# A change to a kernel

A Trainium2 kernel in raw Bass. Each change is traced through the code before it is run; then its result is given, and at the end why.

## The inputs

From the reference program:

~~~python
kernel_name = 'mk_recurrent_d2_jaxref_r8_71ac75'
~~~

The reference program's inputs, by name, type and shape:

~~~text
L0_attn_x: float32 [4, 1024, 128]
L0_attn_W_in: float32 [128, 512]
L0_attn_conv_w: float32 [256, 4]
L0_attn_conv_b: float32 [256]
L0_attn_W_x: float32 [256, 96]
L0_attn_W_dt: float32 [64, 256]
L0_attn_b_dt: float32 [256]
L0_attn_A_log: float32 [256, 16]
L0_attn_D_param: float32 [256]
L0_attn_W_out: float32 [256, 128]
L0_ffn_gate_w: float32 [8, 128]
L0_ffn_w1: float32 [8, 128, 352]
L0_ffn_w2: float32 [8, 352, 128]
L0_ffn_w3: float32 [8, 128, 352]
L0_ffn_sw1: float32 [128, 192]
L0_ffn_sw2: float32 [192, 128]
L0_ffn_sw3: float32 [128, 192]
L1_attn_queries: float32 [4, 32, 128]
L1_attn_combiners: float32 [4, 128, 32]
L1_ffn_gate_w: float32 [8, 128]
L1_ffn_w_gate: float32 [8, 128, 176]
L1_ffn_w_up: float32 [8, 128, 176]
L1_ffn_w_down: float32 [8, 176, 128]
L1_ffn_sw_gate: float32 [128, 176]
L1_ffn_sw_up: float32 [128, 176]
L1_ffn_sw_down: float32 [176, 128]
L1_ffn_shared_gate_w: float32 [1, 128]
~~~

## The kernel

This version passes the check below. Parts that the changes do not touch are left out, as marked.

~~~python
from contextlib import ExitStack
import concourse.bass as bass
from concourse import mybir
F32 = mybir.dt.float32
U32 = mybir.dt.uint32
ALU = mybir.AluOpType
ACT = mybir.ActivationFunctionType
AX = mybir.AxisListType.X
P = 128
NB, L = 4, 1024
CT = L // P
HALF = 512
CH = NB * L // HALF
HT = HALF // P
NS = 16
DI = 256
DK = DI // P
R = 64
NE = 8
TOPK = 2
H0, S0, H1 = 352, 192, 176
HID = {(0, "routed"): H0, (0, "shared"): S0, (1, "routed"): H1, (1, "shared"): H1}
TILES = (TOPK * L + NE * (P - 1)) // P
YROWS = (TILES + CT) * P
GB = 2
NG = NS // GB
EPS = 1e-5
STEPS = CH * NS
def chunks(width):
    return [min(P, width - a) for a in range(0, width, P)]
def make_plan():
    extras = {}
    def at(step, *stage):
        extras.setdefault(step, []).append(stage)
    avail = {}
    def front(l, b, s, per_step):
        at(s, "norm", l, b)
        at(s + 1, "xT", l, b, 0)
        at(s + 1, "xT", l, b, 1)
        at(s + 1, "logits", l, b)
        at(s + 2, "top", l, b)
        at(s + 3, "route", l, b)
        at(s + 3, "rank", l, b)
        at(s + 4, "slots", l, b)
        for i in range(TOPK * CT):
            at(s + 4 + i // per_step, "scatter", l, b, i)
        if l == 1:
            at(s + 3, "gram", b)
            at(s + 4, "mixmat", b)
            at(s + 5, "attn", b, 0)
            at(s + 6, "attn", b, 1)
        avail[l, b, "shared"] = s + 2
        avail[l, b, "routed"] = s + 5 + TOPK * CT // per_step
    def mixer_front(q, s):
        for k in range(DK):
            at(s, "xs", q, k)
        at(s + 1, "conv", q, 0)
        at(s + 2, "conv", q, 1)
        at(s + 3, "xc", q)
        at(s + 4, "dbl", q)
        at(s + 5, "ct", q)
        at(s + 6, "dtr", q)
        at(s + 7, "soft", q)
        at(s + 8, "dt", q)
    for q in range(1, CH):
        mixer_front(q, 16 * (q - 1) + 5)
    for q in range(CH):
        at(16 * q + 13, "z", q, 0)
        at(16 * q + 14, "z", q, 1)
    for b in range(1, NB):
        at(32 * (b - 1) + 1, "xload", b)
        front(0, b, 32 * (b - 1) + 1, 3)
    avail[0, 0, "shared"] = avail[0, 0, "routed"] = 0
    for b in range(NB):
        s = 32 * (b + 1)
        at(s, "fetch", 0, b)
        at(s + 1, "combine", 0, b)
        front(1, b, s + (12 if b < NB - 2 else 2), 3 if b < NB - 1 else 8)
    order = [(l, b, kind, i) for l in range(2) for b in range(NB)
             for kind, count in (("shared", CT), ("routed", TILES)) for i in range(count)]
    todo = {0: [j for j in order if j[0] == 0], 1: [j for j in order if j[0] == 1]}
    lanes = {0: [], 1: []}
    starts = {}
    last = {}
# ... lines 85 to 101 left out
    end = step
    for b in range(NB):
        s0 = 32 * (b + 1) - 8
        assert s0 > last[0, b] + 1
        for i in range(TOPK * CT):
            at(s0 + i // 3, "gather", 0, b, i)
        s1 = max(last[1, b] + 3, 32 * min(b + 3, NB) + 1)
        if s1 > STEPS - 24:
            s1 = max(s1, STEPS + 8 + 4 * b)
        per = 3 if s1 < STEPS else 8
        at(s1, "fetch", 1, b)
        for i in range(TOPK * CT):
            at(s1 + i // per, "gather", 1, b, i)
        at(s1 + 15 // per + 1, "combine", 1, b)
    plan = [("xload", 0), ("norm", 0, 0), ("xT", 0, 0, 0), ("xT", 0, 0, 1), ("xs", 0, 0), ("xs", 0, 1),
            ("logits", 0, 0), ("conv", 0, 0), ("conv", 0, 1), ("top", 0, 0), ("xc", 0), ("dbl", 0), ("ct", 0), ("dtr", 0),
            ("route", 0, 0), ("rank", 0, 0), ("soft", 0), ("slots", 0, 0), ("dt", 0)]
    plan += [("scatter", 0, 0, i) for i in range(TOPK * CT)]
    plan += [("decay", 0)]
    running, waiting = [None, None], [None, None]
    fetched, tiled = [0, 0], [0, 0]
    def slot(lane, new, step):
        cur, out = running[lane], waiting[lane]
        if new is None and cur is None and out is None:
# ... lines 126 to 161 left out
def program(nc, T, out):
    plan, lanes = make_plan()
    use, flip_use = {}, {}
    def takes(*key):
        use[key] = len(use) + 1
    fronts, combos = [], []
    for it in plan:
        if it[0] in ("xT", "logits", "rank", "xs", "dbl", "ct", "z", "mix_out", "gram", "attn"):
            takes(*it)
        elif it[0] == "mixmat":
            takes("pm", it[1])
            takes("wm", it[1])
        elif it[0] == "dtr":
            takes("dtr", it[1], 0)
            takes("dtr", it[1], 1)
        elif it[0] == "flip":
            takes(*it)
            if it[2] is not None:
                flip_use[it[1], it[2]] = len(use)
        if it[0] == "norm":
            fronts.append(it[1:])
        if it[0] == "combine":
            combos.append(it[1:])
    front_no = {f: n + 1 for n, f in enumerate(fronts)}
    combo_no = {f: n for n, f in enumerate(combos)}
    gram_no = {f[1]: n + 1 for n, f in enumerate(f for f in fronts if f[0] == 1)}
    routed_before = {i: [sum(j[2] == "routed" for j in lanes[i][:k]) for k in range(len(lanes[i]) + 1)] for i in lanes}
    ends = {(i, j[:2]): k + 1 for i in lanes for k, j in enumerate(lanes[i])}
    mix_stores = [it for it in plan if it[0] in ("mix_out", "attn")]
# ... lines 191 to 195 left out
    with ExitStack() as ctx:
        def sb(name, shape, dt=F32):
            return ctx.enter_context(nc.sbuf_tensor(name, shape, dt))
        def ps(name, shape):
            return ctx.enter_context(nc.psum_tensor(name, shape, F32))
        def sem(name):
            return ctx.enter_context(nc.semaphore(name))
# ... lines 203 to 210 left out
        w_dt = sb("w_dt", [R, DI])
# ... lines 212 to 214 left out
        bdt = sb("bdt", [P, DK])
# ... lines 216 to 220 left out
        NCONST = 3 * P + NE + NE * CT + TILES + NE
        const = sb("const", [P, NCONST])
        ident, before, ones = (const[:, k * P:(k + 1) * P] for k in range(3))
# ... lines 224 to 240 left out
        top = sb("top", [P, CT, 8])
# ... lines 242 to 253 left out
        wts = [[sb(f"wts{l}{b}", [P, CT, TOPK]) for b in range(NB)] for l in range(2)]
        slots = [[sb(f"slots{l}{b}", [P, CT, TOPK], U32) for b in range(NB)] for l in range(2)]
        expert = [[sb(f"expert{l}{b}", [P, TILES], U32) for b in range(NB)] for l in range(2)]
        sg = sb("sg", [P, NB, CT])
        bd = sb("bd", [P, P])
        pm = sb("pm", [P, P])
        bdw = sb("bdw", [P, P])
        gy = sb("gy", [P, TOPK, CT, P])
        so = sb("so", [P, CT, P])
        sr = sb("sr", [P, CT, P])
        xr = sb("xr", [P, CT, P])
        s_st = sb("s_st", [P, HT, P])
        xs = sb("xs", [P, DK, HALF + 3])
        ca = sb("ca", [P, DK, HALF])
        v = sb("v", [P, DK, HALF])
        dbl = sb("dbl", [R + NS, HALF])
        zs = sb("zs", [P, DK, HALF])
        xc = [sb(f"xc{i}", [P, DK, HALF]) for i in range(2)]
        dt = [sb(f"dt{i}", [P, DK, HALF]) for i in range(2)]
        dtx = [sb(f"dtx{i}", [P, DK, HALF]) for i in range(2)]
        ct = sb("ct", [P, 2, HT, NS])
        bcb = sb("bcb", [P, 2, GB, HALF])
# ... lines 276 to 280 left out
        LW, YR = [H0, H1], 4
# ... lines 282 to 287 left out
        def dram(name, shape):
            return nc.dram_tensor(name, shape, F32, kind="Internal").ap()
        b_rows = [dram(f"b_rows{q}", (NS, HALF)) for q in range(CH)]
# ... lines 291 to 299 left out
        pM = ps("pM", [P, 512])
        bank, tile_bank = [pG, p1], [pU, p1]
        TA = 2 * H1
        YA = 3 * P
        mix_loaded, exp_loaded, zeroed, zero_tile = sem("mix_loaded"), sem("exp_loaded"), sem("zeroed"), sem("zero_tile")
        psum_cleared, scaled, decay_exp, prepared = sem("psum_cleared"), sem("scaled"), sem("decay_exp"), sem("prepared")
        bank_full, bank_read = sem("bank_full"), sem("bank_read")
# ... lines 307 to 312 left out
        halo_ready, conv_ready, thc_ready, xc_ready = sem("halo_ready"), sem("conv_ready"), sem("thc_ready"), sem("xc_ready")
        rows_stored, act_chain, ln_ready, dt_ready, dtx_ready = (
            sem("rows_stored"), sem("act_chain"), sem("ln_ready"), sem("dt_ready"), sem("dtx_ready"))
        b_loaded = [sem("b_loaded0"), sem("b_loaded1")]
        tz_ready, y_ready, accT_full = sem("tz_ready"), sem("y_ready"), sem("accT_full")
        decay_ready, dBx_ready, h_ready, hflip_full, sum_done, carried = (
            sem("decay_ready"), sem("dBx_ready"), sem("h_ready"), sem("hflip_full"), sem("sum_done"), sem("carried"))
        mixed_stored, gathered, fetched, combined, mid_stored, out_stored = (
            sem("mixed_stored"), [sem("gathered0"), sem("gathered1")], sem("fetched"), sem("combined"), sem("mid_stored"),
            sem("out_stored"))
        sum_ready, tg_ready = sem("sum_ready"), sem("tg_ready")
# ... lines 324 to 356 left out
            (w2b[0:48, 0:NE, 1, :], v2[:, 128:176, :].rearrange("e h d -> h e d")),
            (w2b[:, NE, 0, :], T["L1_ffn_sw_down"][0:128, :]), (w2b[0:48, NE, 1, :], T["L1_ffn_sw_down"][128:176, :]),
        ]
        by_tile = "(c p) d -> p c d"
        @block.sync
        def _(sp):
            def b_group(G):
                q, g = divmod(G, NG)
                if G % NG == 0:
                    sp.wait_ge(rows_stored, 16 * (q + 1))
                if G >= 2:
                    sp.wait_ge(dBx_ready, GB * (G - 1))
                src = b_rows[q][g * GB:(g + 1) * GB, :].rearrange("(o n) t -> o n t", o=1)
                sp.dma_start(bcb[:, G % 2, :, :], src.broadcast_to([P, GB, HALF])).then_inc(b_loaded[G % 2], 16)
            for kind, *a in plan:
                if kind == "xload":
                    b, = a
                    if b:
                        sp.wait_ge(xn_ready, front_no[0, b - 1])
                    sp.dma_start(x[:], T["L0_attn_x"][b].rearrange(by_tile, p=P)).then_inc(x_in, 16)
                    if b == 0:
                        for dst, src in mix_loads:
                            sp.dma_start(dst, src).then_inc(mix_loaded, 16)
                        sp.wait_ge(zero_tile, 1)
                        for l in range(2):
                            for i in range(2):
                                rows = rows_in[l][i].rearrange(by_tile, p=P)
                                for c in range(0, TILES, CT):
                                    n = min(CT, TILES - c)
                                    sp.dma_start(rows[:, c:c + n, :], gy[:, 0, 0:n, :]).then_inc(zeroed, 16)
                            if l == 0:
                                for dst, src in exp_loads:
                                    sp.dma_start(dst, src).then_inc(exp_loaded, 16)
                elif kind == "dbl":
                    q, = a
                    sp.wait_ge(bank_read, use["dbl", q])
                    sp.dma_start(b_rows[q], dbl[R:R + NS, :]).then_inc(rows_stored, 16)
                    if q == 0:
                        b_group(0)
                elif kind == "scan":
                    N, = a
                    if N % GB == 0 and N // GB + 1 < CH * NG:
                        b_group(N // GB + 1)
                elif kind == "tile":
                    i, k = a
                    l, b, what, t = lanes[i][k]
                    if what == "routed":
                        m = routed_before[i][k]
                        if m >= 4:
                            sp.wait_ge(tile_full[i], m - 3)
                        sp.wait_ge(scattered[l][b % 2], 16 * TOPK * CT * (b // 2 + 1))
                        sp.dma_start(xg[i][:, m % 4, :], rows_in[l][b % 2][t * P:(t + 1) * P, :]).then_inc(tile_in[i][m % 4], 16)
                elif kind == "flip" and a[2] is not None:
                    i, _, k = a
                    l, b, what, t = lanes[i][k]
                    sp.wait_ge(bank_read, use[(kind, *a)])
                    r = t if what == "routed" else TILES + t
                    sp.dma_start(rows_out[l][b][r * P:(r + 1) * P, :], yj[i][:, k % YR, :]).then_inc(out_rows[i][k % YR], 16)
                elif kind in ("mix_out", "attn"):
                    it = (kind, *a)
                    l, b, m = (0, a[0] // 2, a[0] % 2) if kind == "mix_out" else (1, a[0], a[1])
                    sp.wait_ge(bank_read, use[it])
                    sp.dma_start(mixed[l][b][m * HALF:(m + 1) * HALF, :].rearrange(by_tile, p=P), s_st[:]
                                 ).then_inc(mixed_stored, 16)
                elif kind == "fetch":
                    l, b = a
                    n = combo_no[l, b]
                    if n:
                        pl, pb = combos[n - 1]
                        sp.wait_ge(combined, n)
                        if pl == 0:
                            sp.wait_ge(xn_ready, front_no[1, pb])
# ... lines 429 to 431 left out
                    for i in range(2):
                        if (i, (l, b)) in ends:
                            for r in range(min(YR, ends[i, (l, b)])):
                                sp.wait_ge(out_rows[i][r], 16 * ((ends[i, (l, b)] - r + YR - 1) // YR))
                    sp.dma_start(so[:], rows_out[l][b][TILES * P:, :].rearrange(by_tile, p=P)).then_inc(fetched, 16)
                    src = T["L0_attn_x"][b] if l == 0 else mid[b]
                    sp.dma_start(xr[:], src.rearrange(by_tile, p=P)).then_inc(fetched, 16)
                    final = mix_no[("mix_out", 2 * b + 1) if l == 0 else ("attn", b, 1)]
                    sp.wait_ge(mixed_stored, 16 * (final + 1))
                    sp.dma_start(sr[:], mixed[l][b].rearrange(by_tile, p=P)).then_inc(fetched, 16)
                elif kind == "combine":
                    l, b = a
                    sp.wait_ge(combined, combo_no[l, b] + 1)
                    if l == 0:
                        sp.dma_start(mid[b].rearrange(by_tile, p=P), xr[:]).then_inc(mid_stored, 16)
                    else:
                        sp.dma_start(out[b].rearrange(by_tile, p=P), xr[:]).then_inc(out_stored, 16)
            sp.wait_ge(out_stored, 16 * NB)
        @block.gpsimd
        def _(pool):
            for kind, *a in plan:
                if kind == "norm":
                    F = front_no[tuple(a)]
                    if F == 1:
                        pool.wait_ge(mix_loaded, 16 * len(mix_loads))
                    pool.wait_ge(stats_ready, F)
                    if F > 1:
                        pool.wait_ge(xn_ready, F - 1)
                    pool.tensor_scalar(vpe[:], mv[:, :, 1], EPS, None, ALU.add).then_inc(ve_ready, 1)
                    pool.wait_ge(ve_ready, F)
                    pool.tensor_tensor(rstd[:], vpe[:], mhalf, ALU.pow).then_inc(rstd_ready, 1)
                elif kind == "scatter":
                    l, b, i = a
                    c, k = divmod(i, TOPK)
                    if i == 0:
                        pool.wait_ge(slots_ready, front_no[l, b])
                        if b < 2:
                            pool.wait_ge(zeroed, 16 * 4 * ((TILES + CT - 1) // CT))
                        else:
                            for lane in range(2):
                                if (lane, (l, b - 2)) in ends:
                                    pool.wait_ge(tile_full[lane], routed_before[lane][ends[lane, (l, b - 2)]])
                    pool.indirect_dma_start(rows_in[l][b % 2], bass.IndirectOffsetOnAxis(ap=slots[l][b][:, c, k:k + 1], axis=0),
                                            xn[:, c, :], None).then_inc(scattered[l][b % 2], 16)
                elif kind == "gather":
                    l, b, i = a
                    c, k = divmod(i, TOPK)
                    n = combo_no[l, b]
                    if i == 0:
                        for lane in range(2):
                            if (lane, (l, b)) in ends:
                                for r in range(min(YR, ends[lane, (l, b)])):
                                    pool.wait_ge(out_rows[lane][r], 16 * ((ends[lane, (l, b)] - r + YR - 1) // YR))
                        if n:
                            pool.wait_ge(combined, n)
                    pool.indirect_dma_start(gy[:, k, c, :], None, rows_out[l][b],
                                            bass.IndirectOffsetOnAxis(ap=slots[l][b][:, c, k:k + 1], axis=0)
                                            ).then_inc(gathered[n % 2], 16)
                elif kind == "scan":
                    N, = a
                    q, n = divmod(N, NS)
                    G = N // GB
                    if n == 0:
                        pool.wait_ge(dtx_ready, q + 1)
                    if N % GB == 0:
                        pool.wait_ge(b_loaded[G % 2], 16 * (G // 2 + 1))
                    if N >= 2:
                        pool.wait_ge(h_ready, 2 * (N - 1))
                    row = bcb[:, G % 2, N % GB:N % GB + 1, :].broadcast_to([P, DK, HALF])
                    pool.tensor_tensor(dBx[:, N % 2], dtx[q % 2][:], row, ALU.mult).then_inc(dBx_ready, 1)
        @block.tensor
        def _(pe):
            mm = pe.matmul
            def take(*key):
                if use[key] > 1:
                    pe.wait_ge(bank_read, use[key] - 1)
            expert_reg = [[pe.alloc_register(f"expert{i}{j}") for j in range(4)] for i in range(2)]
            expert_of = [[None] * 4, [None] * 4]
            for kind, *a in plan:
# ... lines 511 to 513 left out
                elif kind == "xT":
                    l, b, m = a
                    pe.wait_ge(xn_ready, front_no[l, b])
                    take(*("xT", *a))
                    for c in range(4):
                        last = pe.transpose(pM[:, c * P:(c + 1) * P], xn[:, 4 * m + c, :], ident)
                    last.then_inc(bank_full, 1)
                elif kind == "logits":
                    l, b = a
                    take("logits", l, b)
                    for c in range(CT):
                        last = mm(pM[:, 16 * c:16 * c + NE + l], xnT[l][b % 2][:, c * P:(c + 1) * P], gate[l][:], start=True, stop=True)
                    last.then_inc(bank_full, 1)
                elif kind == "rank":
                    l, b = a
                    pe.wait_ge(picked_ready, front_no[l, b])
                    take("rank", l, b)
                    flat = picked[:].rearrange("p c e -> p (c e)")
# ... lines 532 to 535 left out
                    for c in range(CT):
                        last = mm(pM[:, CT * NE:(CT + 1) * NE], ones, picked[:, c, :], start=(c == 0), stop=(c == CT - 1))
                    last.then_inc(bank_full, 1)
                elif kind == "gram":
                    take("gram", a[0])
                    for c in range(CT):
                        last = mm(pM[:, 0:P], xn[:, c, :], xn[:, c, :], start=(c == 0), stop=(c == CT - 1))
                    last.then_inc(bank_full, 1)
                elif kind == "mixmat":
                    take("pm", a[0])
                    mm(pM[:, 0:P], bd[:], combi[:], start=True, stop=True).then_inc(bank_full, 1)
                    take("wm", a[0])
                    mm(pM[:, 0:P], queryT[:], pm[:], start=True, stop=True).then_inc(bank_full, 1)
                elif kind == "attn":
                    b, m = a
                    take("attn", b, m)
                    for c in range(4):
                        last = mm(pM[:, c * P:(c + 1) * P], xnT[1][0][:, (4 * m + c) * P:(4 * m + c + 1) * P], bdw[:], start=True, stop=True)
                    last.then_inc(bank_full, 1)
                elif kind in ("xs", "z"):
                    q, k = a
                    take(kind, q, k)
                    w = w_in[:, ((kind == "z") * DK + k) * P:((kind == "z") * DK + k + 1) * P]
                    mm(pM[:], w, xnT[0][q // 2 % 2][:, q % 2 * HALF:(q % 2 + 1) * HALF], start=True, stop=True).then_inc(bank_full, 1)
                elif kind == "dbl":
                    q, = a
                    pe.wait_ge(xc_ready, q + 1)
                    take("dbl", q)
                    for k in range(DK):
                        last = mm(pM[0:R + NS, :], w_x[:, k, 0:R + NS], xc[q % 2][:, k, :], start=(k == 0), stop=(k == DK - 1))
                    last.then_inc(bank_full, 1)
                elif kind == "ct":
                    q, = a
                    take("ct", q)
                    for c in range(HT):
                        for k in range(DK):
                            last = mm(pM[:, c * NS:(c + 1) * NS], xc[q % 2][:, k, c * P:(c + 1) * P], w_x[:, k, R + NS:],
                                      start=(k == 0), stop=(k == DK - 1))
                    last.then_inc(bank_full, 1)
                elif kind == "dtr":
                    q, = a
                    for k in range(DK):
                        take("dtr", q, k)
                        mm(pM[:], w_dt[:, k * P:(k + 1) * P], dbl[0:R, :], start=True, stop=True).then_inc(bank_full, 1)
                elif kind == "hflip":
                    N, = a
                    q, n = divmod(N, NS)
                    pe.wait_ge(h_ready, 2 * (N + 1))
                    if n == 0 and q:
                        pe.wait_ge(y_ready, q)
                    for half in range(2):
                        if N:
                            pe.wait_ge(sum_done, 2 * (N - 1) + half + 1)
                        for c in range(2):
                            for k in range(DK):
# ... lines 591 to 593 left out
                elif kind == "mix_out":
                    q, = a
                    pe.wait_ge(sum_done, 2 * NS * (q + 1))
                    for k in range(DK):
                        for c in range(HT):
                            last = pe.transpose(pH[:, k, c * P:(c + 1) * P], acc[:, c, k * P:(k + 1) * P], ident)
                    last.then_inc(accT_full, 1)
                    pe.wait_ge(y_ready, q + 1)
                    take("mix_out", q)
                    for c in range(HT):
                        for k in range(DK):
                            last = mm(pM[:, c * P:(c + 1) * P], y[:, k, c * P:(c + 1) * P], w_out[:, k, :],
                                      start=(k == 0), stop=(k == DK - 1))
                    last.then_inc(bank_full, 1)
                elif kind == "up":
                    i, k, first, ahead = a
# ... lines 610 to 613 left out
                    def transpose_tile(j):
                        l, b, what, t = lanes[i][j]
                        m = routed_before[i][j]
                        pe.wait_ge(tile_in[i][m % 4], 16 * (m // 4 + 1))
                        pe.transpose(tile_bank[i][:, TA:TA + P], xg[i][:, m % 4, :], ident).then_inc(tile_full[i], 1)
                        pe.wait_ge(slots_ready, front_no[l, b])
                        pe.reg_load(expert_reg[i][j % 4], expert[l][b][0:1, t:t + 1])
                        expert_of[i][j % 4] = pe.snap(expert_reg[i][j % 4], min_val=0, max_val=NE - 1)
# ... lines 622 to 640 left out
                elif kind == "flip":
# ... lines 642 to 648 left out
                    if before_k is not None:
# ... lines 650 to 656 left out
                        for m, wd in enumerate(ks):
                            last = mm(pM[:, YA:YA + P], hT[i][0:wd, m * P:(m + 1) * P], w[0:wd, m, :],
                                      start=(m == 0), stop=(m == len(ks) - 1))
                    last.then_inc(bank_full, 1)
        @block.scalar
        def _(act):
            A = act.activation
            def decay(N):
                q, n = divmod(N, NS)
                if n == 0:
                    act.wait_ge(dt_ready, q + 1)
                for k in range(DK):
                    if N:
                        act.wait_ge(h_ready, 2 * (N - 1) + k + 1)
                    A(pA[:, k, :], dt[q % 2][:, k, :], ACT.Exp, scale=am[:, k, n:n + 1]).then_inc(decay_ready, 1)
            for kind, *a in plan:
                if kind == "xload" and a[0] == 0:
                    act.wait_ge(mix_loaded, 16 * len(mix_loads))
                    A(am[:], am[:], ACT.Exp).then_inc(decay_exp, 1)
                    act.wait_ge(prepared, 1)
                elif kind == "xT":
                    l, b, m = a
                    act.wait_ge(bank_full, use["xT", l, b, m])
                    A(xnT[l][b % 2][:, m * 512:(m + 1) * 512], pM[:], ACT.Copy).then_inc(bank_read, 1)
                elif kind == "logits":
                    l, b = a
                    act.wait_ge(bank_full, use["logits", l, b])
                    if front_no[l, b] > 1:
                        act.wait_ge(zl_ready, front_no[l, b] - 1)
                    A(lg[:, :, 0:NE + l], pM[:, 0:16 * CT].rearrange("p (c e) -> p c e", e=16)[:, :, 0:NE + l], ACT.Copy
                      ).then_inc(bank_read, 1)
                elif kind == "rank":
                    l, b = a
                    act.wait_ge(bank_full, use["rank", l, b])
                    A(rk[:].rearrange("p c e -> p (c e)"), pM[:, 0:(CT + 1) * NE], ACT.Copy).then_inc(bank_read, 1)
                elif kind == "gram":
                    b, = a
                    act.wait_ge(bank_full, use["gram", b])
                    for c in range(4):
                        r = slice(32 * c, 32 * c + 32)
                        last = A(bd[r, r], pM[r, r], ACT.Copy)
                    last.then_inc(bank_read, 1)
                elif kind == "top":
                    l, b = a
                    F = front_no[l, b]
                    act.wait_ge(zl_ready, F)
                    A(el[:], zl[:], ACT.Exp).then_inc(el_ready, 1)
                    if l == 1:
                        A(sg[:, b, :], lg[:, :, NE], ACT.Tanh, scale=0.5).then_inc(sg_ready, 1)
                elif kind == "mixmat":
                    b, = a
                    act.wait_ge(bank_full, use["pm", b])
                    A(pm[:], pM[:, 0:P], ACT.Copy).then_inc(bank_read, 1)
                    act.wait_ge(bank_full, use["wm", b])
                    for c in range(4):
                        r = slice(32 * c, 32 * c + 32)
                        last = A(bdw[r, r], pM[r, r], ACT.Copy)
                    last.then_inc(bank_read, 1)
                elif kind in ("attn", "mix_out"):
                    it = (kind, *a)
                    act.wait_ge(bank_full, use[it])
                    if mix_no[it]:
                        act.wait_ge(mixed_stored, 16 * mix_no[it])
                    A(s_st[:].rearrange("p c d -> p (c d)"), pM[:], ACT.Copy).then_inc(bank_read, 1)
                elif kind == "xs":
                    q, k = a
                    act.wait_ge(halo_ready, q + 1)
                    act.wait_ge(bank_full, use["xs", q, k])
                    A(xs[:, k, 3:3 + HALF], pM[:], ACT.Copy).then_inc(bank_read, 1)
                elif kind == "xc":
                    q, = a
# ... lines 728 to 731 left out
                elif kind == "dbl":
                    q, = a
                    act.wait_ge(bank_full, use["dbl", q])
                    if q:
                        act.wait_ge(rows_stored, 16 * q)
                    A(dbl[:], pM[0:R + NS, :], ACT.Copy).then_inc(bank_read, 1)
                elif kind == "ct":
                    q, = a
                    act.wait_ge(bank_full, use["ct", q])
                    A(ct[:, q % 2, :, :].rearrange("p c n -> p (c n)"), pM[:, 0:HT * NS], ACT.Copy).then_inc(bank_read, 1)
                elif kind == "dtr":
                    q, = a
                    act.wait_ge(xc_ready, q + 1)
                    for k in range(DK):
                        act.wait_ge(bank_full, use["dtr", q, k])
                        A(v[:, k, :], pM[:], ACT.Identity, bias=bdt[:, k:k + 1]).then_inc(bank_read, 1)
                elif kind == "soft":
                    q, = a
                    act.wait_ge(bank_read, use["dtr", q, 1])
                    A(ca[:], v[:], ACT.Abs).then_inc(act_chain, 1)
                    act.wait_ge(act_chain, 2 * q + 1)
                    A(ca[:], ca[:], ACT.Exp, scale=-1.0).then_inc(act_chain, 1)
                    act.wait_ge(act_chain, 2 * q + 2)
                    A(dt[q % 2][:], ca[:], ACT.Ln, bias=1.0).then_inc(ln_ready, 1)
                elif kind == "z":
                    q, k = a
                    act.wait_ge(bank_full, use["z", q, k])
                    if q:
                        act.wait_ge(y_ready, q)
                    A(zs[:, k, :], pM[:], ACT.Tanh, scale=0.5).then_inc(tz_ready, 1)
                elif kind == "decay":
                    act.wait_ge(prepared, 2)
                    decay(0)
                elif kind == "scan":
                    N, = a
                    q, n = divmod(N, NS)
                    if N + 1 < STEPS:
                        decay(N + 1)
                    if q % 2 == 0:
                        act.wait_ge(h_ready, 2 * N + 2)
                        A(carry[:, :, n], h[:, N % 2, :, HALF - 1], ACT.Copy).then_inc(carried, 1)
                elif kind == "up":
                    i, k, first, ahead = a
                    l, b, what, t = lanes[i][k]
                    hid = HID[l, what]
                    def copy_tile(j):
                        act.wait_ge(tile_full[i], routed_before[i][j] + 1)
                        A(xgT[i][:], tile_bank[i][:, TA:TA + P], ACT.Copy).then_inc(tile_copied[i], 1)
# ... lines 780 to 789 left out
                elif kind == "flip":
                    i, k, before_k = a
                    act.wait_ge(bank_full, use[("flip", *a)])
                    if before_k is not None:
                        if before_k >= YR:
                            act.wait_ge(out_rows[i][before_k % YR], 16 * (before_k // YR))
                        last = A(yj[i][:, before_k % YR, :], pM[:, YA:YA + P], ACT.Copy)
                    if k is not None:
                        w = P * len(chunks(HID[lanes[i][k][0], lanes[i][k][2]]))
                        last = A(hT[i][:, 0:w], pM[:, 0:w], ACT.Copy)
                    last.then_inc(bank_read, 1)
                elif kind == "combine":
                    l, b = a
                    n = combo_no[l, b]
                    act.wait_ge(sum_ready, n + 1)
                    A(gy[:, 1], gy[:, 0], ACT.Tanh, scale=0.5).then_inc(tg_ready, 1)
        @block.vector
        def _(dve):
            cnt = [0]
            def link(ins):
                cnt[0] += 1
                ins.then_inc(dve_chain, 1)
                dve.wait_ge(dve_chain, cnt[0])
            def per_token(ap, n):
                return ap.rearrange("p (c o) -> p c o", o=1).broadcast_to([P, CT, n])
            dve.memset(gy[:, 0], 0.0).then_inc(zero_tile, 1)
            for t in (pA, pH, pG, pU, p1, pM):
                dve.memset(t[:], 0.0)
# ... lines 818 to 826 left out
            for kind, *a in plan:
                if kind == "norm":
                    l, b = a
                    F = front_no[l, b]
# ... lines 831 to 851 left out
                elif kind == "route":
                    l, b = a
                    F = front_no[l, b]
# ... lines 855 to 938 left out
                elif kind == "scan":
                    N, = a
# ... lines 941 to 951 left out
                elif kind == "sum":
                    N, = a
# ... lines 954 to 972 left out
                elif kind == "mix_out":
# ... lines 974 to 978 left out
                    link(last)
                    dve.wait_ge(bank_read, use["z", q, 1])
                    dve.scalar_tensor_tensor(out=y[:], in0=y[:], scalar=0.5, in1=zs[:], op0=ALU.mult, op1=ALU.mult).then_inc(y_ready, 1)
                elif kind == "tile":
# ... lines 983 to 987 left out
                elif kind == "gate":
# ... lines 989 to 993 left out
                    if k >= 2:
                        dve.wait_ge(bank_full, flip_use[i, k - 2])
                    dve.scalar_tensor_tensor(out=hj[i][:, k % 2, 0:hid], in0=tj[i][:, 0:hid], scalar=1.0, in1=bank[i][:, 0:hid],
                                             op0=ALU.add, op1=ALU.mult).then_inc(a_ready[i], 1)
                    dve.wait_ge(a_ready[i], k + 1)
                    if 2 * hid > 512:
                        dve.wait_ge(gu_full[i], k + 1)
                        if k in tile_ahead:
                            dve.wait_ge(tile_copied[i], tile_ahead[k])
                    dve.tensor_tensor(hj[i][:, k % 2, 0:hid], hj[i][:, k % 2, 0:hid], up, ALU.mult).then_inc(hj_ready[i], 1)
                elif kind == "combine":
                    l, b = a
                    n = combo_no[l, b]
                    dve.wait_ge(gathered[n % 2], 16 * TOPK * CT * (n // 2 + 1))
                    dve.wait_ge(fetched, 48 * (n + 1))
                    for k in range(TOPK):
                        last = dve.tensor_tensor(gy[:, k], gy[:, k], wts[l][b][:, :, k:k + 1].broadcast_to([P, CT, P]), ALU.mult)
                    link(last)
                    if l == 1:
                        link(dve.tensor_tensor(so[:], so[:], per_token(sg[:, b, :], P), ALU.mult))
                    link(dve.tensor_tensor(gy[:, 0], gy[:, 0], gy[:, 1], ALU.add))
                    dve.tensor_tensor(gy[:, 0], gy[:, 0], so[:], ALU.add).then_inc(sum_ready, 1)
                    dve.wait_ge(tg_ready, n + 1)
                    link(dve.scalar_tensor_tensor(out=gy[:, 0], in0=gy[:, 1], scalar=1.0, in1=gy[:, 0], op0=ALU.add, op1=ALU.mult))
                    link(dve.tensor_tensor(gy[:, 0], gy[:, 0], sr[:], ALU.mult))
                    dve.scalar_tensor_tensor(out=xr[:], in0=gy[:, 0], scalar=0.5, in1=xr[:], op0=ALU.mult, op1=ALU.add).then_inc(combined, 1)
                    dve.wait_ge(combined, n + 1)
def kernel(**inputs):
    import numpy as np
    import concourse.bacc as bacc
    from concourse.bass_utils import run_bass_kernel_spmd
    def half(a):
        return np.ascontiguousarray(np.asarray(a).reshape(DK, P).T)
    nc = bacc.Bacc("TRN2", target_bir_lowering=False, num_devices=1)
    arrays = {n: np.ascontiguousarray(inputs[n]) for n in (
        "L0_attn_x", "L0_attn_W_in", "L0_attn_conv_w", "L0_attn_W_x", "L0_attn_W_dt", "L0_attn_A_log", "L0_attn_W_out",
        "L0_ffn_w1", "L0_ffn_w2", "L0_ffn_w3", "L0_ffn_sw1", "L0_ffn_sw2", "L0_ffn_sw3", "L1_ffn_w_gate", "L1_ffn_w_up",
        "L1_ffn_w_down", "L1_ffn_sw_gate", "L1_ffn_sw_up", "L1_ffn_sw_down")}
    arrays["conv_b"], arrays["b_dt"], arrays["D_param"] = (half(inputs["L0_attn_" + n]) for n in ("conv_b", "b_dt", "D_param"))
    arrays["gate0T"] = np.ascontiguousarray(np.asarray(inputs["L0_ffn_gate_w"]).T)
    arrays["gate1T"] = np.ascontiguousarray(
        np.concatenate([np.asarray(inputs["L1_ffn_gate_w"]), np.asarray(inputs["L1_ffn_shared_gate_w"])]).T)
    arrays["combi"] = np.ascontiguousarray(np.asarray(inputs["L1_attn_combiners"]).transpose(1, 0, 2).reshape(P, P))
    arrays["queryT"] = np.ascontiguousarray(np.asarray(inputs["L1_attn_queries"]).transpose(2, 0, 1).reshape(P, P))
    row = np.ones((P, 1), np.float32)
    arrays["const"] = np.ascontiguousarray(np.concatenate([
        np.eye(P), np.triu(np.ones((P, P)), 1), np.ones((P, P)), row * np.arange(NE), row * np.tile(P * np.arange(CT), NE),
        row * np.arange(TILES), row * np.full(NE, -0.5)], axis=1).astype(np.float32))
    T = {n: nc.dram_tensor(f"in_{n}", a.shape, mybir.dt.from_np(a.dtype), kind="ExternalInput").ap() for n, a in arrays.items()}
    out = nc.dram_tensor("out_0", (NB, L, P), F32, kind="ExternalOutput").ap()
    program(nc, T, out)
    r = run_bass_kernel_spmd(nc, [{f"in_{n}": a for n, a in arrays.items()}], core_ids=[0])
    return r.results[0]["out_0"]
~~~

## The check

Each version is built for the chip and then run in the instruction-level simulator with its race detector on. The run must end, and the outputs must be finite and agree with the reference within bounds. A version can fail by a data race, a semaphore race, a deadlock, NaN or inf, wrong values, a read of memory that it has not written, or a refusal by the build. The simulator fills memory that was never written with NaN and refuses most reads of bytes that still belong to an earlier tile. The race detector takes semaphore waits and drains, with what follows from them, as order. Queue order serves between TensorE's matmuls and transposes, except in the row-tile case below; on another engine it does not order a compute instruction's write after an earlier compute instruction's read, whatever the distance. It also counts as data races, when nothing orders them, two engines on one PSUM bank and 32-partition quadrant, reads included; two matmuls from different row tiles of one tiling mode into one bank and quadrant; and two Pool instructions in which different Q7 cores both read or both write the same 16 partitions, the cores being counted from each operand's start partition. A wait on an engine's compute instruction covers its earlier compute instructions. Most reads of SBUF or PSUM bytes last written under another tensor's name are refused, padding included.

## Change 1, to the kernel above

~~~diff
--- before.py
+++ after.py
@@ -36,46 +36,49 @@
     def front(l, b, s, per_step):
         at(s, "norm", l, b)
         at(s + 1, "xT", l, b, 0)
-        at(s + 1, "xT", l, b, 1)
-        at(s + 1, "logits", l, b)
-        at(s + 2, "top", l, b)
-        at(s + 3, "route", l, b)
-        at(s + 3, "rank", l, b)
-        at(s + 4, "slots", l, b)
+        at(s + 2, "xT", l, b, 1)
+        at(s + 3, "logits", l, b)
+        at(s + 4, "top", l, b)
+        at(s + 5, "route", l, b)
+        at(s + 5, "rank", l, b)
+        at(s + 6, "slots", l, b)
         for i in range(TOPK * CT):
-            at(s + 4 + i // per_step, "scatter", l, b, i)
+            at(s + 6 + i // per_step, "scatter", l, b, i)
         if l == 1:
-            at(s + 3, "gram", b)
-            at(s + 4, "mixmat", b)
-            at(s + 5, "attn", b, 0)
-            at(s + 6, "attn", b, 1)
-        avail[l, b, "shared"] = s + 2
-        avail[l, b, "routed"] = s + 5 + TOPK * CT // per_step
+            at(s + 1, "gram", b)
+            at(s + 2, "pm", b)
+            at(s + 3, "wm", b)
+            at(s + 4, "attn", b, 0)
+            at(s + 5, "attn", b, 1)
+        avail[l, b, "shared"] = s + 3
+        avail[l, b, "routed"] = s + 7 + TOPK * CT // per_step
     def mixer_front(q, s):
-        for k in range(DK):
-            at(s, "xs", q, k)
-        at(s + 1, "conv", q, 0)
-        at(s + 2, "conv", q, 1)
-        at(s + 3, "xc", q)
-        at(s + 4, "dbl", q)
-        at(s + 5, "ct", q)
-        at(s + 6, "dtr", q)
-        at(s + 7, "soft", q)
-        at(s + 8, "dt", q)
+        at(s, "xs", q, 0)
+        at(s + 1, "xs", q, 1)
+        at(s + 2, "conv", q, 0)
+        at(s + 3, "conv", q, 1)
+        at(s + 4, "xc", q)
+        at(s + 5, "dbl", q)
+        at(s + 6, "ct", q)
+        at(s + 6, "dtr", q, 0)
+        at(s + 7, "dtr", q, 1)
+        at(s + 8, "soft", q)
+        at(s + 9, "dt", q)
     for q in range(1, CH):
         mixer_front(q, 16 * (q - 1) + 5)
     for q in range(CH):
-        at(16 * q + 13, "z", q, 0)
-        at(16 * q + 14, "z", q, 1)
+        at(16 * q + 2, "z", q, 0)
+        at(16 * q + 4, "z", q, 1)
     for b in range(1, NB):
-        at(32 * (b - 1) + 1, "xload", b)
+        at(max(0, 32 * (b - 1) - 6), "xload", b)
         front(0, b, 32 * (b - 1) + 1, 3)
     avail[0, 0, "shared"] = avail[0, 0, "routed"] = 0
     for b in range(NB):
         s = 32 * (b + 1)
         at(s, "fetch", 0, b)
-        at(s + 1, "combine", 0, b)
-        front(1, b, s + (12 if b < NB - 2 else 2), 3 if b < NB - 1 else 8)
+        for part in range(3):
+            at(s + 1 + part, "combine", 0, b, part)
+        front(1, b, s + (13 if b < NB - 2 else 4), 3 if b < NB - 1 else 8)
     order = [(l, b, kind, i) for l in range(2) for b in range(NB)
              for kind, count in (("shared", CT), ("routed", TILES)) for i in range(count)]
     todo = {0: [j for j in order if j[0] == 0], 1: [j for j in order if j[0] == 1]}
@@ -105,16 +108,17 @@
         assert s0 > last[0, b] + 1
         for i in range(TOPK * CT):
             at(s0 + i // 3, "gather", 0, b, i)
-        s1 = max(last[1, b] + 3, 32 * min(b + 3, NB) + 1)
+        s1 = max(last[1, b] + 3, 32 * min(b + 3, NB) + 5)
         if s1 > STEPS - 24:
             s1 = max(s1, STEPS + 8 + 4 * b)
         per = 3 if s1 < STEPS else 8
         at(s1, "fetch", 1, b)
         for i in range(TOPK * CT):
             at(s1 + i // per, "gather", 1, b, i)
-        at(s1 + 15 // per + 1, "combine", 1, b)
+        for part in range(3):
+            at(s1 + 15 // per + 1 + part, "combine", 1, b, part)
     plan = [("xload", 0), ("norm", 0, 0), ("xT", 0, 0, 0), ("xT", 0, 0, 1), ("xs", 0, 0), ("xs", 0, 1),
-            ("logits", 0, 0), ("conv", 0, 0), ("conv", 0, 1), ("top", 0, 0), ("xc", 0), ("dbl", 0), ("ct", 0), ("dtr", 0),
+            ("logits", 0, 0), ("conv", 0, 0), ("conv", 0, 1), ("top", 0, 0), ("xc", 0), ("dbl", 0), ("ct", 0), ("dtr", 0, 0), ("dtr", 0, 1),
             ("route", 0, 0), ("rank", 0, 0), ("soft", 0), ("slots", 0, 0), ("dt", 0)]
     plan += [("scatter", 0, 0, i) for i in range(TOPK * CT)]
     plan += [("decay", 0)]
@@ -166,22 +170,16 @@
         use[key] = len(use) + 1
     fronts, combos = [], []
     for it in plan:
-        if it[0] in ("xT", "logits", "rank", "xs", "dbl", "ct", "z", "mix_out", "gram", "attn"):
+        if it[0] in ("xT", "logits", "rank", "xs", "dbl", "ct", "dtr", "z", "mix_out", "gram", "pm", "wm", "attn"):
             takes(*it)
-        elif it[0] == "mixmat":
-            takes("pm", it[1])
-            takes("wm", it[1])
-        elif it[0] == "dtr":
-            takes("dtr", it[1], 0)
-            takes("dtr", it[1], 1)
         elif it[0] == "flip":
             takes(*it)
             if it[2] is not None:
                 flip_use[it[1], it[2]] = len(use)
         if it[0] == "norm":
             fronts.append(it[1:])
-        if it[0] == "combine":
-            combos.append(it[1:])
+        if it[0] == "combine" and it[3] == 0:
+            combos.append(it[1:3])
     front_no = {f: n + 1 for n, f in enumerate(fronts)}
     combo_no = {f: n for n, f in enumerate(combos)}
     gram_no = {f[1]: n + 1 for n, f in enumerate(f for f in fronts if f[0] == 1)}
@@ -360,14 +358,6 @@
         by_tile = "(c p) d -> p c d"
         @block.sync
         def _(sp):
-            def b_group(G):
-                q, g = divmod(G, NG)
-                if G % NG == 0:
-                    sp.wait_ge(rows_stored, 16 * (q + 1))
-                if G >= 2:
-                    sp.wait_ge(dBx_ready, GB * (G - 1))
-                src = b_rows[q][g * GB:(g + 1) * GB, :].rearrange("(o n) t -> o n t", o=1)
-                sp.dma_start(bcb[:, G % 2, :, :], src.broadcast_to([P, GB, HALF])).then_inc(b_loaded[G % 2], 16)
             for kind, *a in plan:
                 if kind == "xload":
                     b, = a
@@ -391,12 +381,6 @@
                     q, = a
                     sp.wait_ge(bank_read, use["dbl", q])
                     sp.dma_start(b_rows[q], dbl[R:R + NS, :]).then_inc(rows_stored, 16)
-                    if q == 0:
-                        b_group(0)
-                elif kind == "scan":
-                    N, = a
-                    if N % GB == 0 and N // GB + 1 < CH * NG:
-                        b_group(N // GB + 1)
                 elif kind == "tile":
                     i, k = a
                     l, b, what, t = lanes[i][k]
@@ -439,8 +423,8 @@
                     final = mix_no[("mix_out", 2 * b + 1) if l == 0 else ("attn", b, 1)]
                     sp.wait_ge(mixed_stored, 16 * (final + 1))
                     sp.dma_start(sr[:], mixed[l][b].rearrange(by_tile, p=P)).then_inc(fetched, 16)
-                elif kind == "combine":
-                    l, b = a
+                elif kind == "combine" and a[2] == 2:
+                    l, b = a[:2]
                     sp.wait_ge(combined, combo_no[l, b] + 1)
                     if l == 0:
                         sp.dma_start(mid[b].rearrange(by_tile, p=P), xr[:]).then_inc(mid_stored, 16)
@@ -541,9 +525,10 @@
                     for c in range(CT):
                         last = mm(pM[:, 0:P], xn[:, c, :], xn[:, c, :], start=(c == 0), stop=(c == CT - 1))
                     last.then_inc(bank_full, 1)
-                elif kind == "mixmat":
+                elif kind == "pm":
                     take("pm", a[0])
                     mm(pM[:, 0:P], bd[:], combi[:], start=True, stop=True).then_inc(bank_full, 1)
+                elif kind == "wm":
                     take("wm", a[0])
                     mm(pM[:, 0:P], queryT[:], pm[:], start=True, stop=True).then_inc(bank_full, 1)
                 elif kind == "attn":
@@ -573,10 +558,11 @@
                                       start=(k == 0), stop=(k == DK - 1))
                     last.then_inc(bank_full, 1)
                 elif kind == "dtr":
-                    q, = a
-                    for k in range(DK):
-                        take("dtr", q, k)
-                        mm(pM[:], w_dt[:, k * P:(k + 1) * P], dbl[0:R, :], start=True, stop=True).then_inc(bank_full, 1)
+                    q, k = a
+                    if k == 0:
+                        pe.wait_ge(bank_read, use["dbl", q])
+                    take("dtr", q, k)
+                    mm(pM[:], w_dt[:, k * P:(k + 1) * P], dbl[0:R, :], start=True, stop=True).then_inc(bank_full, 1)
                 elif kind == "hflip":
                     N, = a
                     q, n = divmod(N, NS)
@@ -669,6 +655,14 @@
                     if N:
                         act.wait_ge(h_ready, 2 * (N - 1) + k + 1)
                     A(pA[:, k, :], dt[q % 2][:, k, :], ACT.Exp, scale=am[:, k, n:n + 1]).then_inc(decay_ready, 1)
+            def b_group(G):
+                q, g = divmod(G, NG)
+                if g == 0:
+                    act.wait_ge(rows_stored, 16 * (q + 1))
+                if G >= 2:
+                    act.wait_ge(dBx_ready, GB * (G - 1))
+                src = b_rows[q][g * GB:(g + 1) * GB, :].rearrange("(o n) t -> o n t", o=1)
+                act.dma_start(bcb[:, G % 2, :, :], src.broadcast_to([P, GB, HALF])).then_inc(b_loaded[G % 2], 16)
             for kind, *a in plan:
                 if kind == "xload" and a[0] == 0:
                     act.wait_ge(mix_loaded, 16 * len(mix_loads))
@@ -703,10 +697,12 @@
                     A(el[:], zl[:], ACT.Exp).then_inc(el_ready, 1)
                     if l == 1:
                         A(sg[:, b, :], lg[:, :, NE], ACT.Tanh, scale=0.5).then_inc(sg_ready, 1)
-                elif kind == "mixmat":
+                elif kind == "pm":
                     b, = a
                     act.wait_ge(bank_full, use["pm", b])
                     A(pm[:], pM[:, 0:P], ACT.Copy).then_inc(bank_read, 1)
+                elif kind == "wm":
+                    b, = a
                     act.wait_ge(bank_full, use["wm", b])
                     for c in range(4):
                         r = slice(32 * c, 32 * c + 32)
@@ -740,11 +736,11 @@
                     act.wait_ge(bank_full, use["ct", q])
                     A(ct[:, q % 2, :, :].rearrange("p c n -> p (c n)"), pM[:, 0:HT * NS], ACT.Copy).then_inc(bank_read, 1)
                 elif kind == "dtr":
-                    q, = a
-                    act.wait_ge(xc_ready, q + 1)
-                    for k in range(DK):
-                        act.wait_ge(bank_full, use["dtr", q, k])
-                        A(v[:, k, :], pM[:], ACT.Identity, bias=bdt[:, k:k + 1]).then_inc(bank_read, 1)
+                    q, k = a
+                    if k == 0:
+                        act.wait_ge(xc_ready, q + 1)
+                    act.wait_ge(bank_full, use["dtr", q, k])
+                    A(v[:, k, :], pM[:], ACT.Identity, bias=bdt[:, k:k + 1]).then_inc(bank_read, 1)
                 elif kind == "soft":
                     q, = a
                     act.wait_ge(bank_read, use["dtr", q, 1])
@@ -760,6 +756,7 @@
                         act.wait_ge(y_ready, q)
                     A(zs[:, k, :], pM[:], ACT.Tanh, scale=0.5).then_inc(tz_ready, 1)
                 elif kind == "decay":
+                    b_group(0)
                     act.wait_ge(prepared, 2)
                     decay(0)
                 elif kind == "scan":
@@ -767,6 +764,8 @@
                     q, n = divmod(N, NS)
                     if N + 1 < STEPS:
                         decay(N + 1)
+                    if N % GB == 0 and N // GB + 1 < CH * NG:
+                        b_group(N // GB + 1)
                     if q % 2 == 0:
                         act.wait_ge(h_ready, 2 * N + 2)
                         A(carry[:, :, n], h[:, N % 2, :, HALF - 1], ACT.Copy).then_inc(carried, 1)
@@ -798,8 +797,8 @@
                         w = P * len(chunks(HID[lanes[i][k][0], lanes[i][k][2]]))
                         last = A(hT[i][:, 0:w], pM[:, 0:w], ACT.Copy)
                     last.then_inc(bank_read, 1)
-                elif kind == "combine":
-                    l, b = a
+                elif kind == "combine" and a[2] == 1:
+                    l, b = a[:2]
                     n = combo_no[l, b]
                     act.wait_ge(sum_ready, n + 1)
                     A(gy[:, 1], gy[:, 0], ACT.Tanh, scale=0.5).then_inc(tg_ready, 1)
@@ -1002,22 +1001,26 @@
                             dve.wait_ge(tile_copied[i], tile_ahead[k])
                     dve.tensor_tensor(hj[i][:, k % 2, 0:hid], hj[i][:, k % 2, 0:hid], up, ALU.mult).then_inc(hj_ready[i], 1)
                 elif kind == "combine":
-                    l, b = a
+                    l, b, part = a
                     n = combo_no[l, b]
-                    dve.wait_ge(gathered[n % 2], 16 * TOPK * CT * (n // 2 + 1))
-                    dve.wait_ge(fetched, 48 * (n + 1))
-                    for k in range(TOPK):
-                        last = dve.tensor_tensor(gy[:, k], gy[:, k], wts[l][b][:, :, k:k + 1].broadcast_to([P, CT, P]), ALU.mult)
-                    link(last)
-                    if l == 1:
-                        link(dve.tensor_tensor(so[:], so[:], per_token(sg[:, b, :], P), ALU.mult))
-                    link(dve.tensor_tensor(gy[:, 0], gy[:, 0], gy[:, 1], ALU.add))
-                    dve.tensor_tensor(gy[:, 0], gy[:, 0], so[:], ALU.add).then_inc(sum_ready, 1)
-                    dve.wait_ge(tg_ready, n + 1)
-                    link(dve.scalar_tensor_tensor(out=gy[:, 0], in0=gy[:, 1], scalar=1.0, in1=gy[:, 0], op0=ALU.add, op1=ALU.mult))
-                    link(dve.tensor_tensor(gy[:, 0], gy[:, 0], sr[:], ALU.mult))
-                    dve.scalar_tensor_tensor(out=xr[:], in0=gy[:, 0], scalar=0.5, in1=xr[:], op0=ALU.mult, op1=ALU.add).then_inc(combined, 1)
-                    dve.wait_ge(combined, n + 1)
+                    if part == 0:
+                        dve.wait_ge(gathered[n % 2], 16 * TOPK * CT * (n // 2 + 1))
+                        for k in range(TOPK):
+                            last = dve.tensor_tensor(gy[:, k], gy[:, k], wts[l][b][:, :, k:k + 1].broadcast_to([P, CT, P]), ALU.mult)
+                        link(last)
+                        link(dve.tensor_tensor(gy[:, 0], gy[:, 0], gy[:, 1], ALU.add))
+                    elif part == 1:
+                        dve.wait_ge(fetched, 48 * (n + 1))
+                        if l == 1:
+                            link(dve.tensor_tensor(so[:], so[:], per_token(sg[:, b, :], P), ALU.mult))
+                        dve.tensor_tensor(gy[:, 0], gy[:, 0], so[:], ALU.add).then_inc(sum_ready, 1)
+                    else:
+                        dve.wait_ge(tg_ready, n + 1)
+                        link(dve.scalar_tensor_tensor(out=gy[:, 0], in0=gy[:, 1], scalar=1.0, in1=gy[:, 0], op0=ALU.add, op1=ALU.mult))
+                        link(dve.tensor_tensor(gy[:, 0], gy[:, 0], sr[:], ALU.mult))
+                        dve.scalar_tensor_tensor(out=xr[:], in0=gy[:, 0], scalar=0.5, in1=xr[:], op0=ALU.mult, op1=ALU.add
+                                                 ).then_inc(combined, 1)
+                        dve.wait_ge(combined, n + 1)
 def kernel(**inputs):
     import numpy as np
     import concourse.bacc as bacc
~~~

### Trace

1. Hunks in order.
- `front`: xT 1, logits, top, route, rank, slots and scatters move later; gram, pm, wm and attn are re-spaced; avail shifts.
- `mixer_front`: xs 1 moves one step on, dtr becomes two items, dt moves to s+9. z moves to 16q+2 and 16q+4; xload moves earlier; combine becomes three parts.
- Layer 1 combines start from +5. The prelude lists dtr twice. `takes` covers pm, wm and dtr; combos count part 0.
- `b_group` moves from sync to scalar: bcb, b_loaded, rows_stored, dBx_ready.
- Sync stores at part 2. PE and ACT split mixmat (bd, pm, bdw, bank pM) and dtr (v, dbl). ACT combine is part 1. DVE combine is split (gy, so, sr, xr).
- Left out: parts of `make_plan`, `slot`, and the DVE handlers for norm, route, z, scan and sum. Nothing is guessed about their text.

2. Bank pM numbering. Every `takes` gives one use; each item is one bank_full and one bank_read. Before, dtr took two keys in one item; now two items take one each, and ACT emits one bank_read per item. The same holds for pm and wm. PE `take` waits for bank_read of use-1, so the chain stays strictly alternating. Closed.

3. Layer 1 order: s+1 xT 0, gram; s+2 xT 1, pm; s+3 logits, wm; s+4 attn 0; s+5 attn 1.
- Is xn ready for gram? xT 0 on PE waited for xn_ready first.
- Is bd ready for pm? `take("pm")` waits for bank_read at or above gram's use.
- pm to wm, and bdw to attn 0, close by the same count.
- Attn 1 reads xnT columns 512 to 1023, written at xT 1, a lower use. Logits reads both halves, both of lower use.
- For the next batch, ACT overwrites bd only after bank_full of the new gram, which PE issues behind the old pm; PE's matmuls complete in program order (the Trainium skill, TensorE page).

4. Is xn safe against the next norm now that gram precedes xT 1? The norm's waits are left out. Scatters still come last: slots depend on rank, rank on logits, logits on xT 1, so a wait on the scatters would cover every PE reader. Fronts do not overlap: (0,2) starts at 33, its last scatter is at 33+6+5=44, and (1,0) starts at 32+13=45. (0,3) spans 65 to 76 and (1,1) starts at 77. (1,2) starts at 100, (1,3) at 132.

5. Mixer chain for chunk q, with s=16(q-1)+5. dbl is at 16q-6, dtr at 16q-5 and 16q-4, soft at 16q-3, dt at 16q-2.
- decay(16q) runs in ACT scan 16q-1 and waits `dt_ready, q + 1`; dt sits one step earlier, so no later item is awaited.
- dtr 1 lacks xc_ready, but the same ACT queue met it at dtr 0.
- soft waits bank_read of dtr 1.
- dbl q+1 overwrites dbl after its own bank_full, behind both dtr matmuls, and after `rows_stored` 16(q+1).

6. `b_group` on ACT. For G=0 at "decay": `rows_stored` 16 comes from the sync store of the prelude's dbl, earlier in the plan. At scan 0, G=1 goes out with no bcb reuse. At scan 2, G=2 waits dBx_ready >= 2: pool steps 0 and 1, the readers of slot 0. In general the readers of group G-2 end at step 2G-3, count 2G-2, which equals `GB * (G - 1)`.
- Deadlock? At ACT scan N, decay(N+1) first waits for h of step N, which already needs dBx of N; the wait for N is then met. Pool step N+2 needs this group, and N+1 uses the loaded one. No cycle.
- At q's first group, N=16q-2, rows_stored 16(q+1) needs the store at dbl, step 16q-6. Sync's items before it depend on plan items no later than those ACT has already passed.
- b_loaded: G+2 is issued only after pool read group G, so no two loads share one semaphore in flight. rows_stored is serial, because dbl q is written after store q-1 finished. ACT may issue HWDGE DMAs (the Trainium skill, DMA page).

7. What did sync lose? Waits on rows_stored and dBx_ready. Its remaining DMAs carry their own waits where they need them: tiles on scattered and tile_full, stores on bank_read, combined or zero_tile, fetch on combined and out_rows, xload on xn_ready. None leaned on dBx_ready.

8. xload earlier: b=1 at step 0, b=2 at 26, b=3 at 58. `xn_ready, front_no[0, b - 1]` protects x; those norms are in the prelude, at 1 and at 33. The layer 1 residual is in xr, as fetch's xn_ready guard shows. Closed.

9. z moved to 16q+2. ACT waits `y_ready, q`, given by DVE in mix_out(q-1). If mix_out(q-1) stood after z in the plan, ACT, DVE and bank pM would block each other. `slot` is left out. A printed line settles it: fetch (0,b) at step 32(b+1) waits `mixed_stored, 16 * (final + 1)` for mix_out 2b+1, and the same sync queue issues that store. The earlier kernel ends, so mix_out(2b+1) precedes that step's fetch, that is, it comes by step 16q for q=2b+2. Odd chunks are presumably placed alike. Step 16q+2 is later. zs is overwritten after y_ready; mix_out q waits bank_read of z q 1, now much earlier.

10. Combine. Part 0 reads gy and wts after gathered, so it needs no fetched; both products are covered by `link(last)`, and the add is linked. Part 1 waits fetched before so, then sum_ready. ACT at part 1 writes gy 1 after sum_ready. Part 2 waits tg_ready, which follows sum_ready, so DVE's own write is ordered too. Gathers of the next combo wait `combined, n`.
- Times: (0,b) ends at s+3, and norm (1,b) is at s+4 at the earliest. (1,0) fetches from 101, after (0,2) ends at 99, and if at 101 ends at 109, before the gathers at 120.
- In the tail, s1=140 gives parts 142, 143, 144, and the next fetch may be at 144. The `at` calls for the earlier b come first, so part 2 and its store precede that fetch.

11. Could the later avail break `assert s0 > last[0, b] + 1`? Routed avail moves by two steps; for b=1 it is 13 against a bound of 56. The lane filler is left out; the slack looks ample.

12. Weighing: no printed fault. The riskiest new accesses are z's zs write, closed by `act.wait_ge(y_ready, q)` with the order argument of step 9, and the bcb load on ACT, closed by `act.wait_ge(dBx_ready, GB * (G - 1))`. If something does fail, a deadlock through the unseen schedule is likeliest. The forecast is a pass.

Verdict before the run: it passes the check (chance of passing: 83 in 100).

### Result

The version passed the check.

## Why change 1 passed

A near version deadlocked:

~~~text
DeadlockException: Deadlock detected!
simulate(): machine quiescent with 7 timeline(s) still parked — deadlock:
  Core 0: PL waits for DVE, DVE waits for PL.
  Core 0: PL is stuck at I-2048 (RegisterMove, just before kernel.py:471): combined (Sem149) is 2 and must be >= 3. DVE I-19364 (TensorScalarPtr, kernel.py:1021) would add 1, but comes 36 instructions after I-19307, where DVE is stuck; 5 more instructions would add to it.
[cut]
~~~

From that version to this one:

~~~diff
--- before.py
+++ after.py
@@ -109,5 +109,5 @@
         for i in range(TOPK * CT):
             at(s0 + i // 3, "gather", 0, b, i)
-        s1 = max(last[1, b] + 3, 32 * min(b + 3, NB) + 1)
+        s1 = max(last[1, b] + 3, 32 * min(b + 3, NB) + 5)
         if s1 > STEPS - 24:
             s1 = max(s1, STEPS + 8 + 4 * b)
~~~

The fragile place is the first layer 1 gather. Combos are numbered in plan order, so (0,2) is 2 and (1,0) is 3. On Pool, `if n:` / `pool.wait_ge(combined, n)` holds gather (1,0) until `combined` is 3, which DVE adds only in part 2 of combine (0,2). That combine now spans steps 97, 98 and 99 (fetch at 96). The gathers run at `s1`, and Pool also supplies `dBx` for every scan, so a gather placed before part 2 stops the queue that DVE needs to reach part 2.

With `32 * min(b + 3, NB) + 5`, `s1` for b=0 is at least 101, after 99. The rule comes from the code: each engine runs the plan in order, so a wait must not precede the item that meets it when the path to that item needs the waiting engine.

The near version had `+ 1`, allowing 97. Its message fits: Pool stuck with `combined` 2 needing 3, and DVE stuck 36 instructions short of adding it, waiting for Pool, likely for a later scan's `dBx_ready` (the message does not name that semaphore). In the kernel before, combine was one item at 97, and its `at` call comes before the gathers', which likely kept it first within the step; the emitting lines are left out.

On a chip. No chip run of this version is shown, and a pass in the simulator leaves that open.

The trace in hindsight. The forecast was right. Step 10 decided it: "(1,0) fetches from 101, after (0,2) ends at 99", together with "Gathers of the next combo wait `combined, n`". It gave the order without spelling out the Pool and DVE cycle that the order prevents.

Step 1 is false in "Layer 1 combines start from +5": `s1` places the fetch and the first gathers, and with 3 gathers a step the combine parts follow at `s1` + 6, + 7 and + 8, so 107 to 109 from 101.

Step 9 rested on the left-out `slot` and a "presumably" for odd chunks; step 11 on the left-out lane filler; step 4 on the norm's unprinted waits; step 10's 140 on the unprinted `last`. The pass settles these doubts for the simulator only.

To carry over. When one plan item is split over several steps, recheck every later item, on each engine, that waits for the semaphore now raised only by the last part: it must come after that part wherever the path to that part needs the waiting engine.
